# Splitting the adjacency transpose into an early spilled part and a late on-chip part, and deferring three of the x-high copies

A Trainium2 kernel in raw Bass, reviewed for correctness before it was run.

## The reference

~~~python
import numpy as np
import jax
import jax.numpy as jnp
def _softmax(x, axis=-1):
    return jax.nn.softmax(x, axis=axis)
def _gelu(x):
    return jax.nn.gelu(x, approximate=True)
def _silu(x):
    return jax.nn.silu(x)
def _sigmoid(x):
    return jax.nn.sigmoid(x)
def _layernorm(x, axis=-1, eps=1e-05):
    m = jnp.mean(x, axis=axis, keepdims=True)
    v = jnp.var(x, axis=axis, keepdims=True)
    return (x - m) / jnp.sqrt(v + eps)
def _scatter_add(tgt, idx, src, axis=0):
    return tgt.at[idx].add(src)
def _segment_sum(src, seg, n):
    return jax.ops.segment_sum(src, seg, n)
kernel_name = 'mk_gnn_resnorm_d2_gnn_r8_e12472'
def setup_inputs(seed: int=0):
    np.random.seed(seed)
    _w = jnp.asarray
    def _rec_inputs():
        import jax
        import jax.numpy as jnp
        _gk = jax.random.key(seed)
        x = -0.0002117 + 1 * jax.random.normal(jax.random.fold_in(_gk, 1), (1250, 512), jnp.float32)
        _s = jax.random.randint(jax.random.fold_in(_gk, 2), (10000,), 0, 1250, jnp.int32)
        _d = jax.random.randint(jax.random.fold_in(_gk, 3), (10000,), 0, 1250, jnp.int32)
        _loop = jnp.arange(1250, dtype=jnp.int32)
        src = jnp.concatenate([_s, _d, _loop])
        dst = jnp.concatenate([_d, _s, _loop])
        _o = jnp.argsort(dst, stable=True)
        src = src[_o]
        dst = dst[_o]
        return (x, src, dst)
    x, src, dst = _rec_inputs()
    def _L0_gnn_setup():
        import jax, jax.numpy as jnp
        import numpy as np
        BN_EPS = 1e-05
        def batch_norm(h, gamma, beta):
            mu = jnp.mean(h, axis=0)
            var = jnp.var(h, axis=0)
            return (h - mu) * jax.lax.rsqrt(var + BN_EPS) * gamma + beta
        key = jax.random.key(seed)
        ks = jax.random.split(key, 6)
        N, E, dim = (6250, 200000, 512)
        hidden = dim * 2
        x = jax.random.normal(ks[0], (N, dim), dtype=jnp.float32)
        edge_index = jax.random.randint(ks[1], (2, E), 0, N, dtype=jnp.int64)
        s1 = 1.0 / np.sqrt(dim)
        s2 = 1.0 / np.sqrt(hidden)
        return {'x': x, 'edge_index': edge_index, 'eps': jnp.float32(0.0), 'W1': jax.random.uniform(ks[2], (dim, hidden), jnp.float32, -s1, s1), 'b1': jnp.zeros((hidden,), jnp.float32), 'g1': jnp.ones((hidden,), jnp.float32), 'be1': jnp.zeros((hidden,), jnp.float32), 'W2': jax.random.uniform(ks[3], (hidden, dim), jnp.float32, -s2, s2), 'b2': jnp.zeros((dim,), jnp.float32), 'g2': jnp.ones((dim,), jnp.float32), 'be2': jnp.zeros((dim,), jnp.float32)}
    _L0_gnn_all = _L0_gnn_setup()
    _L0_gnn_in = {k: v for k, v in _L0_gnn_all.items() if k in ('eps', 'W1', 'b1', 'g1', 'be1', 'W2', 'b2', 'g2', 'be2')}
    del _L0_gnn_all
    def _L1_gnn_setup():
        import jax, jax.numpy as jnp
        import numpy as np
        N = 6250
        E = 50000
        D_IN = 512
        D_HID = 256
        D_OUT = 512
        key = jax.random.key(seed)
        k1, k2, k3, k4 = jax.random.split(key, 4)
        x = jax.random.normal(k1, (N, D_IN), dtype=jnp.float32)
        edge_index = jax.random.randint(k2, (2, E), 0, N, dtype=jnp.int64)
        W1 = jax.random.normal(k3, (D_IN, D_HID), dtype=jnp.float32) * (1.0 / np.sqrt(D_IN))
        b1 = jnp.zeros((D_HID,), dtype=jnp.float32)
        W2 = jax.random.normal(k4, (D_HID, D_OUT), dtype=jnp.float32) * (1.0 / np.sqrt(D_HID))
        b2 = jnp.zeros((D_OUT,), dtype=jnp.float32)
        return {'x': x, 'edge_index': edge_index, 'W1': W1, 'b1': b1, 'W2': W2, 'b2': b2}
    _L1_gnn_all = _L1_gnn_setup()
    _L1_gnn_in = {k: v for k, v in _L1_gnn_all.items() if k in ('W1', 'b1', 'W2', 'b2')}
    del _L1_gnn_all
    return {'x': x, 'src': src, 'dst': dst, 'L0_gnn_eps': _L0_gnn_in['eps'], 'L0_gnn_W1': _L0_gnn_in['W1'], 'L0_gnn_b1': _L0_gnn_in['b1'], 'L0_gnn_g1': _L0_gnn_in['g1'], 'L0_gnn_be1': _L0_gnn_in['be1'], 'L0_gnn_W2': _L0_gnn_in['W2'], 'L0_gnn_b2': _L0_gnn_in['b2'], 'L0_gnn_g2': _L0_gnn_in['g2'], 'L0_gnn_be2': _L0_gnn_in['be2'], 'L1_gnn_W1': _L1_gnn_in['W1'], 'L1_gnn_b1': _L1_gnn_in['b1'], 'L1_gnn_W2': _L1_gnn_in['W2'], 'L1_gnn_b2': _L1_gnn_in['b2']}
def reference(x, src, dst, L0_gnn_eps, L0_gnn_W1, L0_gnn_b1, L0_gnn_g1, L0_gnn_be1, L0_gnn_W2, L0_gnn_b2, L0_gnn_g2, L0_gnn_be2, L1_gnn_W1, L1_gnn_b1, L1_gnn_W2, L1_gnn_b2):
    import jax
    import jax.numpy as jnp
    def _L0_gnn_ref(x, edge_index, eps, W1, b1, g1, be1, W2, b2, g2, be2):
        import jax, jax.numpy as jnp
        import numpy as np
        BN_EPS = 1e-05
        def batch_norm(h, gamma, beta):
            mu = jnp.mean(h, axis=0)
            var = jnp.var(h, axis=0)
            return (h - mu) * jax.lax.rsqrt(var + BN_EPS) * gamma + beta
        N = x.shape[0]
        src, dst = (edge_index[0], edge_index[1])
        agg = jax.ops.segment_sum(x[src], dst, num_segments=N)
        h = (1.0 + eps) * x + agg
        h = jax.nn.relu(batch_norm(h @ W1 + b1, g1, be1))
        h = h @ W2 + b2
        h = jax.nn.relu(batch_norm(h, g2, be2))
        return x + h
    def _L1_gnn_ref(x, edge_index, W1, b1, W2, b2):
        import jax, jax.numpy as jnp
        import numpy as np
        N = 6250
        E = 50000
        D_IN = 512
        D_HID = 256
        D_OUT = 512
        h = jax.nn.relu(x @ W1 + b1) @ W2 + b2
        row, col = (edge_index[0], edge_index[1])
        agg = jax.ops.segment_sum(h[col], row, num_segments=h.shape[0])
        return h + agg
    edge_index = jnp.stack([src, dst])
    x = _layernorm(x + _L0_gnn_ref(x, edge_index, L0_gnn_eps, L0_gnn_W1, L0_gnn_b1, L0_gnn_g1, L0_gnn_be1, L0_gnn_W2, L0_gnn_b2, L0_gnn_g2, L0_gnn_be2), axis=-1)
    x = _layernorm(x + _L1_gnn_ref(x, edge_index, L1_gnn_W1, L1_gnn_b1, L1_gnn_W2, L1_gnn_b2), axis=-1)
    return x
_drawn_inputs = setup_inputs
def setup_inputs(seed=0):
    import zlib
    import numpy as np
    out = dict(_drawn_inputs(seed))
    spreads = {'L0_gnn_b1': (0.0, 0.8),
     'L0_gnn_g1': (1.0, 0.2),
     'L0_gnn_be1': (0.0, 0.622),
     'L0_gnn_b2': (0.0, 0.8),
     'L0_gnn_g2': (1.0, 0.2),
     'L0_gnn_be2': (0.0, 0.1),
     'L1_gnn_b1': (0.0, 0.1),
     'L1_gnn_b2': (0.0, 0.1)}
    factors = {}
    for name, (base, spread) in spreads.items():
        noise = np.random.default_rng([zlib.crc32(name.encode()), seed]).standard_normal(out[name].shape)
        drawn = base * np.exp(spread * noise) if base else spread * noise
        out[name] = jnp.asarray(drawn.astype(out[name].dtype))
    for name, factor in factors.items():
        out[name] = (out[name] * factor).astype(out[name].dtype)
    return out
~~~

## The kernel before

This version passed the check below.

Parts that the change does not touch are left out, as marked.

~~~python
from contextlib import ExitStack
import concourse.bass as bass
from concourse import mybir
from concourse.alu_op_type import AluOpType as ALU
F32 = mybir.dt.float32
F32R = mybir.dt.float32r
BF16 = mybir.dt.bfloat16
I32 = mybir.dt.int32
ACT = mybir.ActivationFunctionType
AX_X = mybir.AxisListType.X
P = 128
EPS = 1e-5
BANK = 512
def cdiv(a, b):
    return -(-a // b)
def gnn_kernel(nc, x, src, dst, eps, w1, b1, g1, be1, w2, b2, g2, be2, lw1, lb1, lw2, lb2, out, a_spill):
    N, D = x.shape
    (E,) = src.shape
    H = w1.shape[1]
    L = lw1.shape[1]
    NT = cdiv(N, P)
    rows = [min(P, N - P * k) for k in range(NT)]
    DT, HT, LT = D // P, H // P, L // P
    WIN = 10
    NW = N // WIN
    RUN = 2 * P
    WG = 5
    NG = NW // WG
    KEYS = NT * WIN
    GCOLS = WG * KEYS
    ER = NW
    EC = E // ER
    assert N % WIN == 0 and NW % WG == 0 and E % ER == 0 and GCOLS <= BANK and NW <= P
    CH = [(0, 250), (250, 750), (750, 1250)]
    CHG = [5, 15, 25]
    assert CH[-1][1] == N and all(g * WG * WIN == c[1] for g, c in zip(CHG, CH))
    last_order = [1, 2, 0]
    BT = HT + DT
    BIG = 4096.0
    ctx = ExitStack()
    with ctx:
        def sem(name):
            return ctx.enter_context(nc.semaphore(name))
        base = cdiv(nc.sbuf_base, 64) * 64
        KB = 1024
# ... lines 46 to 48 left out
        R_W = R_W1S + DT * H * 4
        assert R_W >= R_H0 + 2 * DT * N * 4
        R_HOT = R_W + 32 * KB
        R_MISC = R_HOT + 2 * cdiv(N * 4, 64) * 64
# ... lines 53 to 67 left out
        AT = at("AT", [P, NT, N], F32R, R_AT)
# ... lines 69 to 84 left out
        A = [at("A0", [P, 8, N], F32R, R_X2), at("A1", [P, NT - 8, N], F32R, R_AT)]
# ... lines 86 to 94 left out
        TMP = [R_W]
# ... lines 96 to 136 left out
        epsc = misc("epsc", [P, 1], F32)
        par = misc("par", [P, 3 * BT], F32)
        lb1r = misc("lb1r", [1, L], F32)
        lb1h = misc("lb1h", [1, L], F32R)
# ... lines 141 to 156 left out
        xtl = at("xtl", [P, 2, D], F32R, R_H0 + DT * N * 4 + 4 * KB)
        stage = [at(f"stage{i}", [P, BANK], F32, R_X + (16 + 2 * i) * KB) for i in range(2)]
        stage += [u32[:, :, :].rearrange("p a b -> p (a b)")]
        stage += [misc(f"stage{i}", [P, BANK], F32) for i in range(3, 5)]
        assert cursor[0] <= nc.sbuf_usable_end, (cursor[0], nc.sbuf_usable_end)
        ps = ctx.enter_context(nc.psum_tensor("ps", [P, 8, BANK], F32))
        dst_in, prev_in, src_in, eps_in_s, par_in, lb1_in, b2_in = (
            sem(n) for n in ("dst_in", "prev_in", "src_in", "eps_in_s", "par_in", "lb1_in", "b2_in"))
        x_in, x_in2, w1_in, w2_in, lw_in, x_again = (sem(n) for n in ("x_in", "x_in2", "w1_in", "w2_in", "lw_in", "x_again"))
        stored = sem("stored")
        spilled = [sem(f"spilled{i}") for i in range(len(stage))]
        A_in = [sem(f"A_in{i}") for i in range(cdiv(NT, 2))]
        runs_asked = sem("runs_asked")
        prev_set, const, ident_set = sem("prev_set"), sem("const"), sem("ident_set")
        dve = sem("dve")
        pool = sem("pool")
        rowsel, rowed, start_set, run_d_in, run_s_in = (
            sem(n) for n in ("rowsel", "rowed", "start_set", "run_d_in", "run_s_in"))
        keys_set, keys_T, counted, flag_set, par_T, par_set, diag_set = (
            sem(n) for n in ("keys_set", "keys_T", "counted", "flag_set", "par_T", "par_set", "diag_set"))
        xh_set, xl_set, w1h_set, w1l_set = (sem(n) for n in ("xh_set", "xl_set", "w1h_set", "w1l_set"))
        hot, built, AT_set = sem("hot"), sem("built"), sem("AT_set")
        gen_hot, gen_used, gen_sum, gen_copied = (
            sem(n) for n in ("gen_hot", "gen_used", "gen_sum", "gen_copied"))
        h0_sum, h0h_set, h0l_set = sem("h0_sum"), sem("h0h_set"), sem("h0l_set")
        z_sum, z_part, var_set, std_set, aff_set, act_set = (
            sem(n) for n in ("z_sum", "z_part", "var_set", "std_set", "aff_set", "act_set"))
        a1h_set, a1l_set, a1l_last, w2h_set, w2l_set, deg_set = (
            sem(n) for n in ("a1h_set", "a1l_set", "a1l_last", "w2h_set", "w2l_set", "deg_set"))
        lwh_set, lwl_set = sem("lwh_set"), sem("lwl_set")
        h2_T, ln_var, ln_std_s, ln_aff, x1_set, x1_T, xth_set, xtl_set = (
            sem(n) for n in ("h2_T", "ln_var", "ln_std_s", "ln_aff", "x1_set", "x1_T", "xth_set", "xtl_set"))
        u_sum, u32_set, uh_set, ul_set = (sem(n) for n in ("u_sum", "u32_set", "uh_set", "ul_set"))
        loops_set, A_T, A_act, A_dve, a1_first_used = (
            sem(n) for n in ("loops_set", "A_T", "A_act", "A_dve", "a1_first_used"))
        v_sum, vh_set, vl_set, base_set = sem("v_sum"), sem("vh_set"), sem("vl_set"), sem("base_set")
        y_sum, ln2_mean, ln2_var, ln2_std, ln2_aff, out_even, out_odd = (
            sem(n) for n in ("y_sum", "ln2_mean", "ln2_var", "ln2_std", "ln2_aff", "out_even", "out_odd"))
        full = P * (N // P)
        half = NT // 2
        RING = 6
        def zbank(t, n):
            return 2 + 3 * (t % 2) + n
        def a1(part, kt):
            return part[kt // (HT // 2)][:, kt % (HT // 2), :]
        def a_rows(k):
            return A[0][:, k, :] if k < 8 else A[1][:, k - 8, :]
        AQ = cdiv(N, BANK)
        NJ = NT * AQ
        JT = 6
        assert NJ % JT == 0 and NJ // JT <= HT // 2 + 1 and NJ % len(stage) == 0
        VB = cdiv(LT * N, BANK)
        V0 = 8 - VB
        v_width = [min(BANK, LT * N - BANK * b) for b in range(VB)]
        v_blocks = [(m, b, max(0, b * BANK - m * N), min(N, (b + 1) * BANK - m * N))
                    for m in range(LT) for b in range(m * N // BANK, ((m + 1) * N - 1) // BANK + 1)]
        v_first = {b: m for m, b, _, _ in reversed(v_blocks)}
        v_order = []
        for k in range(NT):
            for m in range(LT):
                for f in (m * N + P * k, m * N + P * k + rows[k] - 1):
                    if f // BANK not in v_order:
                        v_order.append(f // BANK)
        def v_needed(k):
            return 1 + max(v_order.index(f // BANK) for m in range(LT)
                           for f in (m * N + P * k, m * N + P * k + rows[k] - 1))
        def part_cols(j):
            q = j % AQ
            return q * BANK, min(N, (q + 1) * BANK)
        def part_out(j):
            c0, c1 = part_cols(j)
            r = rows[j // AQ]
            return stage[j % len(stage)][0:r, 0:c1 - c0], ps[0:r, j % 2, 0:c1 - c0]
        NI = len(CH) * DT
        units = [(c * DT + d, k) for c in range(len(CH)) for d in range(DT) for k in range(NT)]
        per = DT * NT
        slot_units = [[] for _ in range(NG)]
        for c in range(len(CH) - 1):
            slots = list(range(CHG[c], CHG[c + 1]))
            for j in range(per):
                slot_units[slots[j * len(slots) // per]].append(units[c * per + j])
        tail_units = units[(len(CH) - 1) * per:]
        items_after = [[i for i, k in lot if k == NT - 1] for lot in slot_units]
        block = ctx.enter_context(nc.Block())
        @block.sync
        def _(sp):
# ... lines 243 to 257 left out
            sp.dma_start(w2s[:, :, :], w2.rearrange("(k p) n -> p k n", p=P)).then_inc(w2_in, 16)
            for j in range(NJ):
                sp.wait_ge((A_act, A_dve)[j % 2], j // 2 + 1)
                kd = j // AQ
                c0, c1 = part_cols(j)
                sp.dma_start(a_spill[P * kd:P * kd + rows[kd], c0:c1], part_out(j)[0]
                             ).then_inc(spilled[j % len(stage)], 16)
            sp.wait_ge(z_sum, HT)
            sp.dma_start(lws[:, :, :], lw1.rearrange("(k p) n -> p k n", p=P)).then_inc(lw_in, 16)
            sp.dma_start(lw2s[:, :, :], lw2.rearrange("(k p) n -> p k n", p=P)).then_inc(lw_in, 16)
            for i in range(len(stage)):
                sp.wait_ge(spilled[i], 16 * (NJ // len(stage)))
            sp.wait_ge(w2h_set, HT)
            sp.wait_ge(w2l_set, HT)
            sp.dma_start(xs[:, 0:NT - 1, :], x[0:full, :].rearrange("(t p) d -> p t d", p=P)).then_inc(x_again, 16)
            sp.dma_start(xs[0:rows[-1], NT - 1, :], x[full:N, :]).then_inc(x_again, 16)
            sp.wait_ge(a1_first_used, 1)
            for i, k in enumerate(range(0, NT, 2)):
                if k == 8:
                    sp.wait_ge(z_part, len(CH))
                if rows[k + 1] == P:
                    sp.dma_start(A[0][:, k:k + 2, :].bitcast(F32), a_spill[P * k:P * k + 2 * P, :].rearrange(
                        "(t p) n -> p t n", p=P)).then_inc(A_in[i], 16)
                else:
                    sp.dma_start(a_rows(k).bitcast(F32), a_spill[P * k:P * k + P, :]).then_inc(A_in[i], 16)
                    sp.dma_start(a_rows(k + 1)[0:rows[k + 1], :].bitcast(F32), a_spill[P * k + P:N, :]).then_inc(A_in[i], 16)
            for k in range(NT):
                sp.wait_ge((out_even, out_odd)[k % 2], k // 2 + 1)
                sp.dma_start(out[P * k:P * k + rows[k], :], xs[0:rows[k], k, :]).then_inc(stored, 16)
            sp.wait_ge(stored, 16 * NT)
            sp.wait_ge(src_in, 16)
        @block.gpsimd
        def _(pl):
            n = [0]
            def link(ins):
# ... lines 293 to 302 left out
            nc.gpsimd.iota(iota2[:, :, :], pattern=[[1, P], [0, 2]], base=0, channel_multiplier=0,
                           allow_small_or_imprecise_dtypes=True).then_inc(const, 1)
            link(nc.gpsimd.memset(ident[:, :], 0.0))
            nc.gpsimd.affine_select(out=ident[:, :], in_=ident[:, :], compare_op=ALU.not_equal, fill=1.0,
                                    base=0, pattern=[[-1, P]], channel_multiplier=1).then_inc(ident_set, 1)
            nc.gpsimd.memset(epsc[:, :], EPS).then_inc(const, 1)
            nc.gpsimd.memset(one_r[:, :].bitcast(F32), 1.0).then_inc(const, 1)
            pl.wait_ge(start_set, 1)
            nc.gpsimd.indirect_dma_start(run_d[0:NW, :], None, dst.rearrange("(e o) -> e o", o=1),
                                         bass.IndirectOffsetOnAxis(ap=start_i[0:NW, :], axis=0)).then_inc(run_d_in, 16)
            nc.gpsimd.indirect_dma_start(run_s[0:NW, :], None, src.rearrange("(e o) -> e o", o=1),
                                         bass.IndirectOffsetOnAxis(ap=start_i[0:NW, :], axis=0)).then_inc(run_s_in, 16)
            nc.gpsimd.memset(asked[:, :], 0.0).then_inc(runs_asked, 1)
            for k in range(NT):
# ... lines 317 to 327 left out
            for k in range(NT):
                own = AT[0:rows[k], k, P * k:P * k + rows[k]]
                nc.gpsimd.tensor_tensor(own, own.bitcast(F32), ident[0:rows[k], 0:rows[k]], ALU.add
                                        ).then_inc(loops_set, 1)
            for t in range(HT):
# ... lines 333 to 358 left out
        def _(act):
            act.dma_start(eps_in[:, :], eps.rearrange("(o d) -> o d", o=1).broadcast_to([P, 1])).then_inc(eps_in_s, 16)
            for r, (v, t) in enumerate(((b1, HT), (g1, HT), (be1, HT), (b2, DT), (g2, DT), (be2, DT))):
                r0 = r * HT if r < 3 else 3 * HT + (r - 3) * DT
                act.dma_start(par_r[r0:r0 + t, :], v.rearrange("(t p) -> t p", p=P)).then_inc(par_in, 16)
            def x_high(k):
                if k == 0:
                    act.wait_ge(x_in, 16)
                if k == half:
                    act.wait_ge(x_in2, 32)
                nc.scalar.activation(xh[0:rows[k], k, :], xs[0:rows[k], k, :], ACT.Copy).then_inc(xh_set, 1)
            def group_out(g):
                act.wait_ge(built, g + 1)
                nc.scalar.activation(
                    AT[:, :, g * WG * WIN:(g + 1) * WG * WIN].rearrange("p k (w d) -> p k w d", w=WG),
                    ps[:, g % 2, 0:GCOLS].rearrange("p (w k d) -> p k w d", w=WG, k=NT), ACT.Copy
                ).then_inc(AT_set, 1)
            def w1_high(d):
                if d == 0:
                    act.wait_ge(w1_in, 16)
                nc.scalar.activation(wh[:, :, d * P:d * P + P], w1s[:, d, :].rearrange("p (m c) -> p m c", c=P),
                                     ACT.Copy).then_inc(w1h_set, 1)
            def h0_high(i):
                c, d = divmod(i, DT)
                c0, c1 = CH[c]
                act.wait_ge(h0_sum, i + 1)
                if i == 0:
                    act.wait_ge(const, 9)
                if i == NI - DT:
                    act.wait_ge(w1l_set, DT)
                nc.scalar.activation(h0h[c][:, d, :], ps[:, 2 + i % 6, 0:c1 - c0], ACT.Copy).then_inc(h0h_set, 1)
            for k in range(NT):
                x_high(k)
            act.wait_ge(flag_set, 1)
            bad = act.value_load(flag[0:1, 0:1], min_val=0, max_val=1)
            with act.If(bad == 0):
                for g in range(NG):
                    group_out(g)
                    if g >= 8 and g % 2 == 0 and (g - 8) // 2 < DT:
                        w1_high((g - 8) // 2)
                    for i in items_after[g]:
                        h0_high(i)
            with act.Else():
                act.wait_ge(AT_set, NG)
                for d in range(DT):
                    w1_high(d)
                for i in range(NI - DT):
                    h0_high(i)
            for i in range(NI - DT, NI):
                h0_high(i)
            def affine(t):
                act.wait_ge(var_set, t + 1)
                nc.scalar.activation(std[:, :], mv[:, 1:2], ACT.Sqrt, bias=epsc[:, :]).then_inc(std_set, 1)
                act.wait_ge(aff_set, t + 1)
                o = a32[t % 2][:, :] if t < HT else h2[:, t - HT, :]
                if t < HT and t >= 2:
                    act.wait_ge(a1l_set, t - 1)
                if t == HT:
# ... lines 417 to 419 left out
                nc.scalar.activation(o[:, 0:n0], ps[:, z0, 0:n0], ACT.Relu, bias=col[:, 3:4],
                                     scale=col[:, 2:3]).then_inc(act_set, 1)
                nc.scalar.activation(o[:, n0:N].rearrange("p (b c) -> p b c", b=2),
                                     ps[:, z0 + 1:z0 + 3, 0:(N - n0) // 2], ACT.Relu, bias=col[:, 3:4],
                                     scale=col[:, 2:3]).then_inc(act_set, 1)
            def w2_high(t):
                act.wait_ge(z_sum, t + 1)
                if t == 0:
                    act.wait_ge(w2_in, 16)
                nc.scalar.activation(wh[:, t, :], w2s[:, t, :], ACT.Copy).then_inc(w2h_set, 1)
            def A_out(j):
                act.wait_ge(A_T, j + 1)
                if j >= len(stage):
                    act.wait_ge(spilled[j % len(stage)], 16 * (j // len(stage)))
                o, i = part_out(j)
                nc.scalar.activation(o, i, ACT.Copy).then_inc(A_act, 1)
            for j in range(0, JT, 2):
                A_out(j)
            for t in range(HT):
                affine(t)
                more = list(range((t + 1) * JT, min(NJ, (t + 2) * JT), 2))
                if more:
                    A_out(more[0])
                if t == 0:
                    act.wait_ge(h0_sum, NI)
                if t == HT // 2:
                    act.wait_ge(A_T, NJ)
                    act.wait_ge(deg_set, NT)
                act.wait_ge(act_set, 2 * t + 2)
                nc.scalar.activation(a1(a1h, t), a32[t % 2][:, :], ACT.Copy).then_inc(a1h_set, 1)
                for j in more[1:2]:
                    A_out(j)
                w2_high(t)
                for j in more[2:]:
                    A_out(j)
            act.wait_ge(lw_in, 32)
            act.wait_ge(lb1_in, 16)
            act.wait_ge(a1l_set, HT - 1)
            act.wait_ge(a1l_last, 1)
            nc.scalar.activation(lw1h[:, :, :], lws[:, :, :], ACT.Copy).then_inc(lwh_set, 1)
            nc.scalar.activation(lw2h[:, :, :], lw2s[:, :, :], ACT.Copy).then_inc(lwh_set, 1)
            nc.scalar.activation(lb1h[:, :], lb1r[:, :], ACT.Copy).then_inc(lwh_set, 1)
            for t in range(HT, BT):
                affine(t)
            def ln_root(k):
                act.wait_ge(ln_var, k + 1)
                r = rows[k]
                nc.scalar.activation(ln_std[0:r, k:k + 1], ln_mv[0:r, k, 1:2], ACT.Sqrt,
                                     bias=epsc[0:r, :]).then_inc(ln_std_s, 1)
            def ln_apply(k):
                act.wait_ge(ln_aff, k + 1)
                r = rows[k]
                nc.scalar.activation(xs[0:r, k, :], xs[0:r, k, :], ACT.Identity, bias=ln_r[0:r, k, 1:2],
                                     scale=ln_r[0:r, k, 0:1]).then_inc(x1_set, 1)
            def xt_high(k):
# ... lines 475 to 480 left out
                nc.scalar.activation(xth[:, k % 2, :].rearrange("p (d c) -> p d c", c=P)[:, :, 0:r],
                                     ps[:, 1, :].rearrange("p (d c) -> p d c", c=P)[:, :, 0:r],
                                     ACT.Copy).then_inc(xth_set, 1)
            def u_relu(k):
                r = rows[k]
                act.wait_ge(u_sum, k + 1)
                if k >= 2:
                    act.wait_ge(ul_set, k - 1)
                nc.scalar.activation(u32[0:r, k % 2, :], ps[0:r, 2, 0:L], ACT.Relu).then_inc(u32_set, 1)
                act.wait_ge(u32_set, k + 1)
                nc.scalar.activation(uh[0:r, k, :], u32[0:r, k % 2, :], ACT.Copy).then_inc(uh_set, 1)
            for s in range(NT + 2):
                if 0 <= s - 1 < NT:
                    xt_high(s - 1)
                if s < NT:
                    ln_root(s)
                    ln_apply(s)
                if 0 <= s - 2 < NT:
                    u_relu(s - 2)
            for i, b in enumerate(v_order):
                act.wait_ge(v_sum, i + 1)
                if i == 0:
                    act.wait_ge(u_sum, NT)
                f = slice(b * BANK, b * BANK + v_width[b])
                nc.scalar.activation(vh[:, f], ps[:, V0 + b, 0:v_width[b]], ACT.Copy).then_inc(vh_set, 1)
            sq = [u32[:, :, :].rearrange("p a b -> p (a b)"), lw1h[:, 0:2, :].rearrange("p a b -> p (a b)")]
            def ln2_root(k):
# ... lines 508 to 522 left out
            for s in range(NT + 1):
                if s < NT:
                    ln2_root(s)
                if s >= 1 and (s - 1) % 2:
                    ln2_apply(s - 1)
        @block.vector
        def _(v):
# ... lines 530 to 546 left out
            link(nc.vector.tensor_tensor(lo_n[0:NW, 1:2], lo_n[0:NW, 0:1], ps[0:NW, 0, EC:EC + 1], ALU.add))
            link(nc.vector.tensor_scalar(lo_n[0:NW, 2:3], lo_n[0:NW, 1:2], float(E - RUN), 0.0, ALU.min, ALU.max))
            nc.vector.tensor_copy(start_i[0:NW, :], lo_n[0:NW, 2:3]).then_inc(start_set, 1)
            v.wait_ge(eps_in_s, 16)
            v.wait_ge(ident_set, 1)
            link(nc.vector.tensor_scalar(eps1[:, :], eps_in[:, :], 1.0, None, ALU.add))
            nc.vector.tensor_scalar(diag[:, :], ident[:, :], eps1[:, 0:1], None, ALU.mult).then_inc(diag_set, 1)
            v.wait_ge(run_d_in, 16)
            link(nc.vector.tensor_scalar(off[0:NW, :], run_d[0:NW, :], win_col[0:NW, 0:1], None, ALU.subtract))
# ... lines 556 to 570 left out
            v.wait_ge(par_T, 1)
            nc.vector.tensor_copy(par[:, :], ps[:, 1, 0:3 * BT]).then_inc(par_set, 1)
            v.wait_ge(keys_T, 1)
            q = ps[:, 0, 0:4 * NW].rearrange("p (a c w) -> p a w c", a=2, c=2)
# ... lines 575 to 595 left out
            EARLY = 2
# ... lines 597 to 610 left out
            with v.Else():
# ... lines 612 to 614 left out
                with v.Fori(0, NT) as h:
# ... lines 616 to 623 left out
                    for c, (c0, c1) in enumerate(CH):
                        nc.vector.tensor_copy(AT[:, bass.ds(h, 1), c0:c1],
                                              ps[:, 2 + c, None, 0:c1 - c0]).then_inc(gen_copied, 1)
                    nc.vector.tensor_scalar(gen_src[0:ER, :], gen_src[0:ER, :], -float(P), None,
# ... lines 628 to 634 left out
            def batch_norm(t):
                if t < BT - 1:
                    v.wait_ge(z_sum, t + 1)
                if t == 0:
                    v.wait_ge(par_set, 1)
                i = t if t < HT else t + 2 * HT
                step = HT if t < HT else DT
                b, g, be = (par[:, i + j * step:i + j * step + 1] for j in range(3))
                for n_c, c in enumerate(last_order if t == BT - 1 else range(len(CH))):
                    c0, c1 = CH[c]
                    if t == BT - 1:
                        v.wait_ge(z_part, n_c + 1)
                    link(nc.vector.bn_stats(stats[:, 6 * c:6 * c + 6], ps[:, zbank(t, c), 0:c1 - c0]))
# ... lines 648 to 653 left out
                if t >= 1:
                    v.wait_ge(act_set, 2 * t)
                link(nc.vector.tensor_tensor(col[:, 2:3], rstd[:, :], g, ALU.mult))
                nc.vector.scalar_tensor_tensor(out=col[:, 3:4], in0=col[:, 1:2], scalar=col[:, 2:3], in1=be,
                                               op0=ALU.mult, op1=ALU.add).then_inc(aff_set, 1)
            def A_out(j):
                v.wait_ge(A_T, j + 1)
                if j >= len(stage):
                    v.wait_ge(spilled[j % len(stage)], 16 * (j // len(stage)))
                o, i = part_out(j)
                nc.vector.tensor_copy(o, i).then_inc(A_dve, 1)
            v.wait_ge(loops_set, NT)
            def degree(k):
                nc.vector.tensor_reduce(deg1[:, k:k + 1], AT[:, k, :].bitcast(F32), AX_X, ALU.add).then_inc(deg_set, 1)
            todo = list(range(NT))
            for t in range(-1, HT):
                if t >= 0:
                    batch_norm(t)
                for j in range((t + 1) * JT + 1, min(NJ, (t + 2) * JT), 2):
                    A_out(j)
                    if todo and t < HT // 2 and j % JT < (JT - 1 if t >= 0 else JT):
                        degree(todo.pop(0))
            assert not todo
            v.wait_ge(a1h_set, HT)
            nc.vector.tensor_tensor(a1(a1l, HT - 1), a32[(HT - 1) % 2][:, :], a1(a1h, HT - 1).bitcast(F32),
                                    ALU.subtract).then_inc(a1l_last, 1)
            for t in range(HT, BT):
                batch_norm(t)
            def ln_stats(k):
                r = rows[k]
                v.wait_ge(h2_T, k + 1)
                link(nc.vector.scalar_tensor_tensor(out=xs[0:r, k, :], in0=xs[0:r, k, :], scalar=2.0,
# ... lines 686 to 717 left out
            for i, b in enumerate(v_order):
                v.wait_ge(vh_set, i + 1)
                f = slice(b * BANK, b * BANK + v_width[b])
                nc.vector.tensor_tensor(vl[:, f], ps[:, V0 + b, 0:v_width[b]], vh[:, f].bitcast(F32),
                                        ALU.subtract).then_inc(vl_set, 1)
# ... lines 723 to 743 left out
        def _(pe):
# ... lines 745 to 762 left out
            pe.wait_ge(par_in, 6 * 16)
            nc.tensor.transpose(ps[:, 1, 0:3 * BT], par_r[0:3 * BT, :], ident[0:3 * BT, 0:3 * BT]).then_inc(par_T, 1)
            pe.wait_ge(keys_set, 2)
            for a, s in enumerate((key, lo_f)):
# ... lines 767 to 784 left out
            def aggregate(i, k):
# ... lines 786 to 797 left out
                for j, part in enumerate((xh, xl)):
                    last = mm(o, part[0:r, k, d * P:d * P + P], AT[0:r, k, c0:c1], start=False,
                              stop=(k == NT - 1 and j == 1), skip_group_check=True)
                if k == NT - 1:
                    last.then_inc(h0_sum, 1)
# ... lines 803 to 812 left out
            with pe.Else():
# ... lines 814 to 830 left out
                for i in range(RING):
                    own(i, 0, half)
                for u in units[0:(len(CH) - 1) * per]:
                    aggregate(*u)
            for u in tail_units:
                aggregate(*u)
            def A_rows(j):
                kd, q = divmod(j, AQ)
                pe.wait_ge(loops_set, kd + 1)
                if j >= 2:
                    pe.wait_ge((A_act, A_dve)[j % 2], j // 2)
                for ks in range(4 * q, min(NT, 4 * q + 4)):
                    o = (ks - 4 * q) * P
                    last = nc.tensor.transpose(ps[0:rows[kd], j % 2, o:o + rows[ks]],
                                               AT[0:rows[ks], ks, P * kd:P * kd + rows[kd]].bitcast(F32),
                                               ident[0:rows[ks], 0:rows[ks]])
                last.then_inc(A_T, 1)
            pe.wait_ge(w1l_set, DT)
            pair_at = [(1, DT - 1), (2, DT // 2 - 1), (2, DT - 1)]
            for t in range(HT):
                if t >= 2:
                    pe.wait_ge(act_set, 2 * t - 2)
                for c, (c0, c1) in enumerate(CH):
                    if t == 0:
                        pe.wait_ge(h0l_set, max(DT * (c + 1), 7 + c))
                    for d in range(DT):
                        for j, (w, h) in enumerate(((wh, h0h), (wl, h0h), (wh, h0l))):
                            last = mm(ps[:, zbank(t, c), 0:c1 - c0], w[:, t, d * P:d * P + P], h[c][:, d, :],
                                      start=(d == 0 and j == 0), stop=(d == DT - 1 and j == 2))
                        if c == len(CH) - 1 and d == DT - 1:
                            last.then_inc(z_sum, 1)
                        if (c, d) in pair_at:
                            j0 = t * JT + 2 * pair_at.index((c, d))
                            for j in range(j0, min(NJ, j0 + 2)):
                                A_rows(j)
            mid = HT // 2
            runs = [(t, 0, HT) for t in range(HT, BT - 2)]
            runs += [(t, k0, k0 + mid) for k0 in (0, mid) for t in (BT - 2, BT - 1)]
            def hidden2(t, k, j, c):
                w, a = ((wh, a1h), (wl, a1h), (wh, a1l))[j]
                c0, c1 = CH[c]
                return mm(ps[:, zbank(t, c), 0:c1 - c0], w[:, k, (t - HT) * P:(t - HT + 1) * P], a1(a, k)[:, c0:c1],
                          start=(k == 0 and j == 0), stop=(k == HT - 1 and j == 2))
            for t, k0, k1 in runs:
                if k0 == 0:
                    pe.wait_ge(act_set, 2 * t - 2)
                for k in range(k0, k1):
                    if t == HT:
                        pe.wait_ge(w2l_set, k + 1)
                        if k < HT - 1:
                            pe.wait_ge(a1l_set, k + 1)
                        else:
                            pe.wait_ge(a1l_last, 1)
                    if (t, k1) != (BT - 1, HT):
                        for j in range(3):
                            for c in range(len(CH)):
                                last = hidden2(t, k, j, c)
                if (t, k1) == (BT - 1, HT):
                    for c in last_order:
                        for k in range(k0, k1):
                            for j in range(3):
                                last = hidden2(t, k, j, c)
                        last.then_inc(z_part, 1)
                elif k1 == HT:
                    last.then_inc(z_sum, 1)
                elif t == BT - 1:
                    last.then_inc(a1_first_used, 1)
            def h2_rows(k):
                r = rows[k]
                if k < 2:
                    assert CH[0][1] >= P
                    pe.wait_ge(act_set, 2 * BT - 1 + k)
                if k >= 1:
                    pe.wait_ge(ln_var, k)
                for m in range(DT):
                    last = nc.tensor.transpose(ps[0:r, 0, m * P:m * P + P], h2[:, m, P * k:P * k + r], ident[:, :])
                last.then_inc(h2_T, 1)
            def x1_cols(k):
# ... lines 909 to 912 left out
                for d in range(DT):
                    last = nc.tensor.transpose(ps[:, 1, d * P:d * P + r], xs[0:r, k, d * P:d * P + P],
                                               ident[0:r, 0:r])
                last.then_inc(x1_T, 1)
            def hidden(k):
                r = rows[k]
                pe.wait_ge(xtl_set, k + 1)
                if k == 0:
                    pe.wait_ge(lwl_set, 3)
                if k >= 1:
                    pe.wait_ge(u32_set, k)
                o = ps[0:r, 2, 0:L]
                mm(o, one_r[:, 0:r], lb1h[:, :], start=True, stop=False)
                mm(o, one_r[:, 0:r], lb1l[:, :], start=False, stop=False)
                for d in range(DT):
                    for j, (xt, w) in enumerate(((xth, lw1h), (xtl, lw1h), (xth, lw1l))):
                        last = mm(o, xt[:, k % 2, d * P:d * P + r], w[:, d, :], start=False,
                                  stop=(d == DT - 1 and j == 2))
                last.then_inc(u_sum, 1)
            def own_and_neighbours(k):
                r = rows[k]
                pe.wait_ge(ul_set, k + 1)
                pe.wait_ge(A_in[k // 2], 16 if rows[k - k % 2 + 1] == P else 32)
                def product(m, j, b, c0, c1):
                    f = m * N - b * BANK
                    return mm(ps[:, V0 + b, f + c0:f + c1], (uh, ul)[j][0:r, k, m * P:m * P + P], a_rows(k)[0:r, c0:c1],
                              start=(k == 0 and j == 0 and v_first[b] == m), stop=(k == NT - 1 and j == 1),
                              skip_group_check=True)
                if k < NT - 1:
                    for m in range(LT):
                        for j in range(2):
                            for mb, b, c0, c1 in v_blocks:
                                if mb == m:
                                    product(m, j, b, c0, c1)
                    return
                for bank in v_order:
                    for m, b, c0, c1 in v_blocks:
                        if b == bank:
                            for j in range(2):
                                last = product(m, j, b, c0, c1)
                    last.then_inc(v_sum, 1)
            for s in range(-1, NT + 3):
                if 0 <= s - 1 < NT:
                    x1_cols(s - 1)
                if 0 <= s - 2 < NT:
                    hidden(s - 2)
                if s + 1 < NT:
                    h2_rows(s + 1)
                if s >= 3:
                    own_and_neighbours(s - 3)
            for k in range(NT):
                r = rows[k]
# ... lines 965 to 967 left out
                for m in range(LT):
                    f = m * N + P * k
                    for j, (part, w) in enumerate(((vh, lw2h), (vl, lw2h), (vh, lw2l))):
                        last = mm(ps[0:r, k % V0, :], part[:, f:f + r], w[:, m, :],
                                  start=(m == 0 and j == 0), stop=(m == LT - 1 and j == 2))
                last.then_inc(y_sum, 1)
_INS = ["x", "src", "dst", "L0_gnn_eps", "L0_gnn_W1", "L0_gnn_b1", "L0_gnn_g1", "L0_gnn_be1", "L0_gnn_W2",
        "L0_gnn_b2", "L0_gnn_g2", "L0_gnn_be2", "L1_gnn_W1", "L1_gnn_b1", "L1_gnn_W2", "L1_gnn_b2"]
def kernel(**inputs):
    import numpy as np
    import concourse.bacc as bacc
    from concourse.bass_utils import run_bass_kernel_spmd
    nc = bacc.Bacc("TRN2", target_bir_lowering=False, num_devices=1)
    arrays, args = {}, []
    for name in _INS:
        a = np.ascontiguousarray(inputs[name]).reshape(np.shape(inputs[name]) or (1,))
        arrays[f"in_{name}"] = a
        args.append(nc.dram_tensor(f"in_{name}", a.shape, mybir.dt.from_np(a.dtype), kind="ExternalInput").ap())
    n, d = inputs["x"].shape
    args.append(nc.dram_tensor("out_0", (n, d), F32, kind="ExternalOutput").ap())
    args.append(nc.dram_tensor("a_spill", (n, n), F32, kind="Internal").ap())
    gnn_kernel(nc, *args)
    r = run_bass_kernel_spmd(nc, [arrays], core_ids=[0])
    return r.results[0]["out_0"]
~~~

## The change

Only the first 1024 columns of each adjacency row are now transposed early, staged, spilled to DRAM and reloaded. The last 226 columns come from source tiles 8 and 9, which the second half of `a1` does not cover. They are transposed after the second matmul into free PSUM banks and copied by ScalarE straight into their place in `A`. This shortens the work interleaved with the first hidden layer, while three x-high copies move behind the first group copies so that the adjacency build starts sooner.

~~~diff
--- before.py
+++ after.py
@@ -186,8 +186,9 @@
         lwh_set, lwl_set = sem("lwh_set"), sem("lwl_set")
         h2_T, ln_var, ln_std_s, ln_aff, x1_set, x1_T, xth_set, xtl_set = (
             sem(n) for n in ("h2_T", "ln_var", "ln_std_s", "ln_aff", "x1_set", "x1_T", "xth_set", "xtl_set"))
         u_sum, u32_set, uh_set, ul_set = (sem(n) for n in ("u_sum", "u32_set", "uh_set", "ul_set"))
+        late_T, late_set = sem("late_T"), sem("late_set")
         loops_set, A_T, A_act, A_dve, a1_first_used = (
             sem(n) for n in ("loops_set", "A_T", "A_act", "A_dve", "a1_first_used"))
         v_sum, vh_set, vl_set, base_set = sem("v_sum"), sem("vh_set"), sem("vl_set"), sem("base_set")
         y_sum, ln2_mean, ln2_var, ln2_std, ln2_aff, out_even, out_odd = (
@@ -200,12 +201,14 @@
         def a1(part, kt):
             return part[kt // (HT // 2)][:, kt % (HT // 2), :]
         def a_rows(k):
             return A[0][:, k, :] if k < 8 else A[1][:, k - 8, :]
-        AQ = cdiv(N, BANK)
+        AQ = N // BANK
+        LATE = AQ * BANK // P
+        W_LATE = N - P * LATE
         NJ = NT * AQ
-        JT = 6
-        assert NJ % JT == 0 and NJ // JT <= HT // 2 + 1 and NJ % len(stage) == 0
+        JT = 4
+        assert NJ // JT == HT // 2 + 1 and NJ % JT == 0 and NJ % len(stage) == 0 and LATE == HT and NT % 2 == 0
         VB = cdiv(LT * N, BANK)
         V0 = 8 - VB
         v_width = [min(BANK, LT * N - BANK * b) for b in range(VB)]
         v_blocks = [(m, b, max(0, b * BANK - m * N), min(N, (b + 1) * BANK - m * N))
@@ -221,9 +224,9 @@
             return 1 + max(v_order.index(f // BANK) for m in range(LT)
                            for f in (m * N + P * k, m * N + P * k + rows[k] - 1))
         def part_cols(j):
             q = j % AQ
-            return q * BANK, min(N, (q + 1) * BANK)
+            return q * BANK, (q + 1) * BANK
         def part_out(j):
             c0, c1 = part_cols(j)
             r = rows[j // AQ]
             return stage[j % len(stage)][0:r, 0:c1 - c0], ps[0:r, j % 2, 0:c1 - c0]
@@ -275,13 +278,13 @@
             for i, k in enumerate(range(0, NT, 2)):
                 if k == 8:
                     sp.wait_ge(z_part, len(CH))
                 if rows[k + 1] == P:
-                    sp.dma_start(A[0][:, k:k + 2, :].bitcast(F32), a_spill[P * k:P * k + 2 * P, :].rearrange(
+                    sp.dma_start(A[0][:, k:k + 2, 0:AQ * BANK].bitcast(F32), a_spill[P * k:P * k + 2 * P, :].rearrange(
                         "(t p) n -> p t n", p=P)).then_inc(A_in[i], 16)
                 else:
-                    sp.dma_start(a_rows(k).bitcast(F32), a_spill[P * k:P * k + P, :]).then_inc(A_in[i], 16)
-                    sp.dma_start(a_rows(k + 1)[0:rows[k + 1], :].bitcast(F32), a_spill[P * k + P:N, :]).then_inc(A_in[i], 16)
+                    sp.dma_start(a_rows(k)[:, 0:AQ * BANK].bitcast(F32), a_spill[P * k:P * k + P, :]).then_inc(A_in[i], 16)
+                    sp.dma_start(a_rows(k + 1)[0:rows[k + 1], 0:AQ * BANK].bitcast(F32), a_spill[P * k + P:N, :]).then_inc(A_in[i], 16)
             for k in range(NT):
                 sp.wait_ge((out_even, out_odd)[k % 2], k // 2 + 1)
                 sp.dma_start(out[P * k:P * k + rows[k], :], xs[0:rows[k], k, :]).then_inc(stored, 16)
             sp.wait_ge(stored, 16 * NT)
@@ -386,20 +389,24 @@
                     act.wait_ge(const, 9)
                 if i == NI - DT:
                     act.wait_ge(w1l_set, DT)
                 nc.scalar.activation(h0h[c][:, d, :], ps[:, 2 + i % 6, 0:c1 - c0], ACT.Copy).then_inc(h0h_set, 1)
-            for k in range(NT):
+            for k in range(NT - 3):
                 x_high(k)
             act.wait_ge(flag_set, 1)
             bad = act.value_load(flag[0:1, 0:1], min_val=0, max_val=1)
             with act.If(bad == 0):
                 for g in range(NG):
                     group_out(g)
+                    if g < 3:
+                        x_high(NT - 3 + g)
                     if g >= 8 and g % 2 == 0 and (g - 8) // 2 < DT:
                         w1_high((g - 8) // 2)
                     for i in items_after[g]:
                         h0_high(i)
             with act.Else():
+                for k in range(NT - 3, NT):
+                    x_high(k)
                 act.wait_ge(AT_set, NG)
                 for d in range(DT):
                     w1_high(d)
                 for i in range(NI - DT):
@@ -446,12 +453,10 @@
                     act.wait_ge(A_T, NJ)
                     act.wait_ge(deg_set, NT)
                 act.wait_ge(act_set, 2 * t + 2)
                 nc.scalar.activation(a1(a1h, t), a32[t % 2][:, :], ACT.Copy).then_inc(a1h_set, 1)
-                for j in more[1:2]:
-                    A_out(j)
                 w2_high(t)
-                for j in more[2:]:
+                for j in more[1:]:
                     A_out(j)
             act.wait_ge(lw_in, 32)
             act.wait_ge(lb1_in, 16)
             act.wait_ge(a1l_set, HT - 1)
@@ -460,8 +465,18 @@
             nc.scalar.activation(lw2h[:, :, :], lw2s[:, :, :], ACT.Copy).then_inc(lwh_set, 1)
             nc.scalar.activation(lb1h[:, :], lb1r[:, :], ACT.Copy).then_inc(lwh_set, 1)
             for t in range(HT, BT):
                 affine(t)
+            def late_out(i):
+                act.wait_ge(late_T, i + 1)
+                k = 2 * i
+                o = ps[:, 2 + i, 0:2 * W_LATE].rearrange("p (t c) -> p t c", t=2)
+                if rows[k + 1] == P:
+                    nc.scalar.activation(A[0][:, k:k + 2, P * LATE:N], o, ACT.Copy).then_inc(late_set, 2)
+                else:
+                    for t in range(2):
+                        r = rows[k + t]
+                        nc.scalar.activation(a_rows(k + t)[0:r, P * LATE:N], o[0:r, t, :], ACT.Copy).then_inc(late_set, 1)
             def ln_root(k):
                 act.wait_ge(ln_var, k + 1)
                 r = rows[k]
                 nc.scalar.activation(ln_std[0:r, k:k + 1], ln_mv[0:r, k, 1:2], ACT.Sqrt,
@@ -488,9 +503,14 @@
                     act.wait_ge(ul_set, k - 1)
                 nc.scalar.activation(u32[0:r, k % 2, :], ps[0:r, 2, 0:L], ACT.Relu).then_inc(u32_set, 1)
                 act.wait_ge(u32_set, k + 1)
                 nc.scalar.activation(uh[0:r, k, :], u32[0:r, k % 2, :], ACT.Copy).then_inc(uh_set, 1)
+            for i in range(3):
+                late_out(i)
             for s in range(NT + 2):
+                if s == 1:
+                    for i in range(3, NT // 2):
+                        late_out(i)
                 if 0 <= s - 1 < NT:
                     xt_high(s - 1)
                 if s < NT:
                     ln_root(s)
@@ -664,17 +684,16 @@
                 nc.vector.tensor_copy(o, i).then_inc(A_dve, 1)
             v.wait_ge(loops_set, NT)
             def degree(k):
                 nc.vector.tensor_reduce(deg1[:, k:k + 1], AT[:, k, :].bitcast(F32), AX_X, ALU.add).then_inc(deg_set, 1)
-            todo = list(range(NT))
             for t in range(-1, HT):
                 if t >= 0:
                     batch_norm(t)
                 for j in range((t + 1) * JT + 1, min(NJ, (t + 2) * JT), 2):
                     A_out(j)
-                    if todo and t < HT // 2 and j % JT < (JT - 1 if t >= 0 else JT):
-                        degree(todo.pop(0))
-            assert not todo
+                    if j % JT == 1:
+                        degree(2 * t + 2)
+                        degree(2 * t + 3)
             v.wait_ge(a1h_set, HT)
             nc.vector.tensor_tensor(a1(a1l, HT - 1), a32[(HT - 1) % 2][:, :], a1(a1h, HT - 1).bitcast(F32),
                                     ALU.subtract).then_inc(a1l_last, 1)
             for t in range(HT, BT):
@@ -838,16 +857,16 @@
                 kd, q = divmod(j, AQ)
                 pe.wait_ge(loops_set, kd + 1)
                 if j >= 2:
                     pe.wait_ge((A_act, A_dve)[j % 2], j // 2)
-                for ks in range(4 * q, min(NT, 4 * q + 4)):
+                for ks in range(4 * q, 4 * q + 4):
                     o = (ks - 4 * q) * P
                     last = nc.tensor.transpose(ps[0:rows[kd], j % 2, o:o + rows[ks]],
                                                AT[0:rows[ks], ks, P * kd:P * kd + rows[kd]].bitcast(F32),
                                                ident[0:rows[ks], 0:rows[ks]])
                 last.then_inc(A_T, 1)
             pe.wait_ge(w1l_set, DT)
-            pair_at = [(1, DT - 1), (2, DT // 2 - 1), (2, DT - 1)]
+            pair_at = [(1, DT - 1), (2, DT - 1)]
             for t in range(HT):
                 if t >= 2:
                     pe.wait_ge(act_set, 2 * t - 2)
                 for c, (c0, c1) in enumerate(CH):
@@ -894,8 +913,17 @@
                 elif k1 == HT:
                     last.then_inc(z_sum, 1)
                 elif t == BT - 1:
                     last.then_inc(a1_first_used, 1)
+            def late_rows(i):
+                for t in range(2):
+                    kd = 2 * i + t
+                    for ks in range(LATE, NT):
+                        o = t * W_LATE + (ks - LATE) * P
+                        last = nc.tensor.transpose(ps[0:rows[kd], 2 + i, o:o + rows[ks]],
+                                                   AT[0:rows[ks], ks, P * kd:P * kd + rows[kd]].bitcast(F32),
+                                                   ident[0:rows[ks], 0:rows[ks]])
+                last.then_inc(late_T, 1)
             def h2_rows(k):
                 r = rows[k]
                 if k < 2:
                     assert CH[0][1] >= P
@@ -918,8 +946,10 @@
                 r = rows[k]
                 pe.wait_ge(xtl_set, k + 1)
                 if k == 0:
                     pe.wait_ge(lwl_set, 3)
+                if k == 0:
+                    pe.wait_ge(late_set, 2)
                 if k >= 1:
                     pe.wait_ge(u32_set, k)
                 o = ps[0:r, 2, 0:L]
                 mm(o, one_r[:, 0:r], lb1h[:, :], start=True, stop=False)
@@ -931,8 +961,10 @@
                 last.then_inc(u_sum, 1)
             def own_and_neighbours(k):
                 r = rows[k]
                 pe.wait_ge(ul_set, k + 1)
+                if k == 0:
+                    pe.wait_ge(late_set, NT)
                 pe.wait_ge(A_in[k // 2], 16 if rows[k - k % 2 + 1] == P else 32)
                 def product(m, j, b, c0, c1):
                     f = m * N - b * BANK
                     return mm(ps[:, V0 + b, f + c0:f + c1], (uh, ul)[j][0:r, k, m * P:m * P + P], a_rows(k)[0:r, c0:c1],
@@ -950,9 +982,15 @@
                         if b == bank:
                             for j in range(2):
                                 last = product(m, j, b, c0, c1)
                     last.then_inc(v_sum, 1)
+            pe.wait_ge(act_set, 2 * BT - 2)
+            for i in range(3):
+                late_rows(i)
             for s in range(-1, NT + 3):
+                if s == 1:
+                    for i in range(3, NT // 2):
+                        late_rows(i)
                 if 0 <= s - 1 < NT:
                     x1_cols(s - 1)
                 if 0 <= s - 2 < NT:
                     hidden(s - 2)
@@ -984,8 +1022,8 @@
         arrays[f"in_{name}"] = a
         args.append(nc.dram_tensor(f"in_{name}", a.shape, mybir.dt.from_np(a.dtype), kind="ExternalInput").ap())
     n, d = inputs["x"].shape
     args.append(nc.dram_tensor("out_0", (n, d), F32, kind="ExternalOutput").ap())
-    args.append(nc.dram_tensor("a_spill", (n, n), F32, kind="Internal").ap())
+    args.append(nc.dram_tensor("a_spill", (n, n // BANK * BANK), F32, kind="Internal").ap())
     gnn_kernel(nc, *args)
     r = run_bass_kernel_spmd(nc, [arrays], core_ids=[0])
     return r.results[0]["out_0"]
~~~

## The check

The check is the build for the chip, then a run in the instruction-level simulator with its race detector on. The run must end, and the outputs must be finite and agree with the reference within bounds. The ways it can end:

A. it passes
B. a data race: two accesses to the same memory (SBUF, PSUM or DRAM) that nothing orders, a PSUM bank conflict among them
C. a semaphore race: a wait that different increments can meet, or an increment or clear that is not ordered with a wait and can change what the wait sees
D. deadlock or hang: instructions wait on each other for ever, whether the build finds the cycle, the simulator stops, or the run times out
E. NaN or inf turns up in an output or on the way
F. wrong values: finite, but they differ from the reference by more than the check allows
G. a read of memory that was never written or still holds another tile's data, or an access out of bounds
H. the build refuses the kernel: no space, an operand or instruction that the hardware rules do not allow, or a check of the builder such as low-precision accumulation
I. the chip stops the program with an error

## The review, before the run

**Constants.** N=1250, NT=10, HT=8, DT=4, BT=12. The new values are AQ=2, LATE=8, W_LATE=226, NJ=20, JT=4. All terms of the new assert hold: 20//4 = 5 = HT//2+1, 20%5 = 0, LATE = HT, and NT is even.

**Early transposes.**
- PE issues j=4t..4t+3 at t=0..4.
- ACT copies j=0,2 before the loop, then two per t through t=3, ending at 18.
- DVE copies 1,3 at t=-1 and ends at 19.
- `degree(2 * t + 2)` and `degree(2 * t + 3)` run once per t in -1..3, which covers 0..9, so `deg_set` reaches NT.
- At t=4, ACT's waits for `A_T` 20 and `deg_set` 10 can be met. `A_rows(18)` needs `A_out(16)`, and `A_rows(19)` needs `A_out(17)`. Both belong to t=3.
- PE at t=4 needs only `act_set` 6, so there is no cycle.
- Each stage is used four times. SP waits for 16*4 on each `spilled`, which matches.

**Late PSUM banks.** `late_rows(i)` writes bank 2+i, up to column 452 of 512.
- Banks 2 to 4 belong to t=10. `pe.wait_ge(act_set, 2 * BT - 2)` is 22, which is the end of `affine(10)`, and that follows its bn_stats.
- Banks 5 and 6 belong to t=11. They are written at s=1, after `h2_rows(1)` has waited for `act_set` 24.
- `hidden(0)` reuses bank 2 behind `late_set` 2, which is exactly `late_out(0)`.
- `own_and_neighbours(0)` reuses banks 3 to 7 behind `late_set` NT. The count is four times 2 plus 1+1 = 10.
- Its `start` on the first block clears each bank's written bits on all quadrants.

**Late destination.** `A[0]` lies over the first half of `a1`, as SP's `a1_first_used` wait shows. `A[1]` lies over `AT` tiles 0 and 1. `late_T` comes from PE after every `hidden2` matmul in program order, so ACT's writes follow all readers. The reload DMA may run at the same time, but it writes columns 0:1024 while ACT writes 1024:1250. `group_out` against `aggregate` already relies on interleaved column ranges being told apart. For tile 9 only 98 rows are written, and only 98 are read.

**Late source.** The transposes read `AT` tiles 8 and 9 long after t=4. The wait at t == HT//2 shows that later `a1` parts reuse `AT`. Two halves of four tiles fill tiles 0 to 7, which is what `LATE == HT` guards. The loop identities are in, because `A_rows(18)` waited for `loops_set` 10.

This is the place that deserves the least trust. The layout lines are not visible, and any L1 weight remainder placed in the last 10000 bytes of `AT` would collide. Visible evidence argues against it for most buffers:
- The `lws` load waits on `z_sum` right before it, which suits the `h0h` and `h0l` space.
- `lw1h` waits on the `a1l` completions, which suits the `a32` space.
- `xtl` is based on `R_H0`.
- `uh` is first written at ACT s=2, behind `late_out(4)`.

The home of `lw1l` and `lw2l` is not shown.

**Late deadlock.** ACT reaches `late_out(0)` after `affine(11)`, and PE's wait needs only `affine(10)`. At ACT s=1, `late_out(3)` needs PE past `h2_rows(1)`, which needs `ln_var` 1 from DVE and nothing later from ACT.

**Deferred x copies.** ACT now waits for `flag_set` and `built` 1..3 before x tiles 7..9. This hangs only if the flag, the hot tiles or groups 0..2 wait on those tiles. Aggregation starts at slot 5. The x-low producer is hidden, probably the Pool loop before the self-loop adds, which is outside that path. Both branches emit all three copies.

**Builder and numerics.** `then_inc(late_set, 2)` on a compute instruction is unusual in the visible code. However, the fallback branch also needs `AT_set` to reach 25, so larger steps are probably used already. The DRAM tensor is 1250×1024 and every slice agrees. The entries are small integers, so the transpose and copy are exact.

Chances: A 0.79, B 0.07, C 0.01, D 0.05, E 0.01, F 0.03, G 0.02, H 0.02, I 0.00.
Forecast: A.

## The result

The version passed the check.

## Which parts matter

Each of these was run through the same check:

- the change without its part at lines 279 to 397 (from `sp.dma_start(A[0][:, k:k + 2, :].bitcast(F32), a_spill[P * k:P * k + 2`) of the kernel before: was refused by the build ("AssertionError: in_.size() = 262144, out.size() = 320000 in_.shape = (128, 2, 1024), out.shape = (128, 2, 1250) /   line 1025, in kernel: gnn_kernel(nc, *args) /   line 244, in gnn_kernel: @block.sync")
- the change without its part at lines 922 to 988 (from `if k >= 1:`) of the kernel before: was refused by the build ("AssertionError: in_.size() = 320000, out.size() = 262144 in_.shape = (128, 2, 1250), out.shape = (128, 2, 1024) /   line 1017, in kernel: gnn_kernel(nc, *args) /   line 244, in gnn_kernel: @block.sync")

## Why

The version passed, so the question is what holds each risky place. Apart from the passing run, two runs leave parts out, and both stop in the build. Their messages compare 1024 columns with 1250. They show that the narrower `a_spill` and the sliced reload `A[0][:, k:k + 2, 0:AQ * BANK]` must change together. They stop before any simulation, so they say nothing of the new semaphore waits.

**Banks 2 to 4.** `late_rows(0..2)` write `ps[0:rows[kd], 2 + i, ...]`. These banks held the sums of t=10.
- Before the new line, PE had waited on `act_set` up to 20, at t=11.
- `affine(10)` brings the count to 22, and its Relu reads these banks.
- `pe.wait_ge(act_set, 2 * BT - 2)` is 22, so the transposes follow those reads.
- With 20 in its place, nothing visible would order PE's writes after that Relu (not run).

**Banks 5 and 6.** These held t=11, whose affine brings `act_set` to 24.
- `late_rows(3)` and `late_rows(4)` stand at s=1. `h2_rows(1)` at s=0 has already waited for 24.
- Issuing all five late units before the loop, behind 22, would have left banks 5 and 6 open to `affine(11)` (not run).

**Reuse by the second layer.** V0 is 3, so its sums take banks 3 to 7, and `hidden` takes bank 2.
- ScalarE alone raises `late_set`, in order: 2 for each of four pairs, then 1+1, which gives 10 = NT.
- `pe.wait_ge(late_set, 2)` can be met only by `late_out(0)`, the reader of bank 2.
- `pe.wait_ge(late_set, NT)` covers banks 3 to 6 and all late columns of `A`.
- The start flag on the first product in each bank clears the written bits that the transposes left, as the Trainium skill's PSUM page describes.

**Source and destination.** `late_T` is raised by PE after every `hidden2`, so ScalarE writes into `A` only after the last reader of `a1`.
- The reload writes columns 0 to 1024 and ScalarE writes 1024 to 1250, so the two do not overlap.
- The late source is `AT` tiles 8 and 9. The addresses of `a1` and of several L1 buffers are left out above.
- The run's matching values and silent race detector indicate that these tiles were intact when read. An overwrite would have changed the last 226 columns of `A`.

**Early counts.** There are 20 parts, four per PE trip at t=0..4.
- `A_rows(18)` needs `A_act` 9, given by parts 0 to 16. `A_rows(19)` needs `A_dve` 9, given by parts 1 to 17.
- Both last copies stand in trip t=3 of their engines. PE's own matmuls at t=4 wait for `act_set` 6, from `affine(2)`.
- `degree` covers tiles 0 to 9 over t=-1..3, so `deg_set` 10 is reached before ScalarE waits for it at t=4.
- Each stage is spilled 4 times, matching SP's wait of 16*4.

**Late order of engines.** On PE, `late_rows(0..2)` come first, then `h2_rows(0)`, `h2_rows(1)`, `late_rows(3..4)` and `hidden(0)`. On ScalarE, `affine(11)` and `late_out(0..2)` come first, then the norm of tile 0, then `late_out(3..4)`. Each ScalarE wait on `late_T` points to an earlier PE line than the PE waits on `late_set`, so these two semaphores form no circle.

**Not settled.** Which side of `act.If(bad == 0)` ran is not shown, so one order of the deferred `x_high` copies is known only to build. Whether the two `late_set` waits are strictly needed is also open. ScalarE issues `late_out(0..4)` ahead of `xt_high(0)`, on which `hidden(0)` appears to depend, so other waits may imply the same order (not run).

## On a chip

Nothing shown ran on a chip. The Trainium skill's PSUM page says that two engines in one bank and quadrant at once raise an error and mostly give wrong data, so a chip run would rest on the same `act_set`, `late_T` and `late_set` waits. Whether the shorter interleaved work saves time is supported by nothing shown.

## The review in hindsight

The review forecast a pass and was right. The deciding step was the bank count: `act_set` 22 is the end of `affine(10)` for banks 2 to 4, the s=1 placement comes after `act_set` 24 for banks 5 and 6, and `late_set` adds up to 10. It also rightly noted that `late_T` follows every `hidden2`, which orders the writes into `A`.

Its least trusted place was the late source in `AT` tiles 8 and 9. It could argue this mostly from waits, the base of `xtl` and the `LATE == HT` assert, because many layout lines are left out above. The passing run now supports that argument for these inputs.

It was thinner on the branch. It says that both sides emit the three `x_high` copies, but it did not say that one run takes only one side. It also called the `late_set` step of 2 unusual and excused it with "larger steps are probably used already", a guess about left-out lines that stays unconfirmed, though the passing run shows that the step of 2 is accepted.

## What to carry to other kernels

When work moves into PSUM banks that an earlier phase has just left, write down for each bank the semaphore value at which its last reader is done, and check that the new writer waits for that value. Here banks 2 to 4, taken together, needed 22 and banks 5 and 6, taken together, needed 24, and the work is issued in two places, one behind each value. When a DRAM buffer is narrowed, change its declaration and every transfer together, since both runs with one side left out were refused by the build on a size mismatch.
